# A change to a kernel

A Trainium2 kernel in Tile. Each change is traced through the code before it is run; then its result is given, and at the end why.

## The inputs

From the reference program:

~~~python
kernel_name = 'mk_gps_d1_gnn_r8_0d0820'
~~~

The reference program's inputs, by name, type and shape:

~~~text
x: float32 [1250, 512]
src: int32 [40000]
dst: int32 [40000]
L0_gnn_W1: float32 [512, 1024]
L0_gnn_b1: float32 [1024]
L0_gnn_W2: float32 [1024, 512]
L0_gnn_b2: float32 [512]
L0_gnn_eps: float32 [1]
L0_mix_W_qkv: float32 [1536, 512]
L0_mix_W_out: float32 [512, 512]
L0_mix_b_out: float32 [512]
L0_ffn_router_w: float32 [16, 512]
L0_ffn_router_b: float32 [16]
L0_ffn_w1: float32 [16, 256, 512]
L0_ffn_b1: float32 [16, 256]
L0_ffn_w2: float32 [16, 512, 256]
L0_ffn_b2: float32 [16, 512]
~~~

## The kernel

This version passes the check below. Parts that the changes do not touch are left out, as marked.

~~~python
from contextlib import ExitStack
import concourse.bass as bass
import concourse.tile as tile
from concourse import mybir
from concourse._compat import with_exitstack
F32 = mybir.dt.float32
F32R = mybir.dt.float32r
F16 = mybir.dt.float16
I32 = mybir.dt.int32
U32 = mybir.dt.uint32
AF = mybir.ActivationFunctionType
ALU = mybir.AluOpType
AX = mybir.AxisListType
PSUM = bass.MemoryType.PSUM
DRAM = bass.MemoryType.DRAM
N = 1250
D = 512
HID = 1024
H, DH = 8, 64
E, FF = 16, 256
NE = 40000
LN_EPS = 1e-5
P = 128
NT = (N + P - 1) // P
ROWS = [min(P, N - t * P) for t in range(NT)]
DC = D // P
HC = HID // P
FC = FF // P
HP = H // 2
GROUPS = [(0, 4), (4, 3), (7, 3)]
CHUNKS = [(t * P, sum(ROWS[t:t + n])) for t, n in GROUPS]
WMAX = max(w for _, w in CHUNKS)
PROJ = [(0, 2), (2, 2), (4, 3), (7, 3)]
GIN = [(7, 3), (0, 3), (3, 4)]
ROUTES = [(7, 3), (0, 3), (3, 2), (5, 2)]
GW = 4 * P
XR = 5
BT = 2
EARLY = 4
SQ = (8, 3)
SQUARES = 64
SCALE_AT = 20
WO = 12
VIA = (12, 13)
NCK = (NE + P - 1) // P
TAIL = NE - (NCK - 1) * P
BANK = 51
def window(c):
    part = (c + 0.5) / NCK
    half = 3 + 19 * (part * (1 - part)) ** 0.5
    lo = max(round(c * P * N / NE - half), 0)
    end = min(int((c * P + P - 1) * N / NE + half) + 1, N)
    split_at = GIN[0][0] * P
    for k in list(range(0, split_at, BANK)) + list(range(split_at, N, BANK)):
        if lo + 1 == k:
            lo = k
        elif k == end - 1:
            end = k
    return lo, end - lo
LO, WIDE = zip(*[window(c) for c in range(NCK)])
WIN = max(WIDE)
AG = 4
SLOTS = 27
MAXSLOTS = E + (2 * N - E) // P
PLACES = E * NT
DUMMY = N
XS = 2048.0
@with_exitstack
def gps_layer(ctx: ExitStack, tc: tile.TileContext, x, edges, spans, eye, g_w1, g_b1, g_w2, g_b2, g_eps,
              w_qkv, w_out, b_out, router_w, router_b, e_w1, e_b1, e_w2, e_b2, out):
    nc = tc.nc
    def f32(ap):
        return ap.bitcast(F32)
    def everywhere(ap, n):
        return bass.AP(tensor=ap.tensor, offset=ap.offset, ap=[[0, n], [1, ap.shape[-1]]])
    const = ctx.enter_context(tc.tile_pool(name="const", bufs=1))
    small = ctx.enter_context(tc.tile_pool(name="small", bufs=4))
    dram = ctx.enter_context(tc.tile_pool(name="dram", bufs=1, space=DRAM))
    d_base = dram.tile([2, P, DC, N], F32, name="d_base")
    d_xr = dram.tile([NT * P, D], F32, name="d_xr")
    d_q = dram.tile([2, D, N], F32, name="d_q")
    d_k = dram.tile([2, D, N], F32, name="d_k")
    d_w = dram.tile([2, E, P, 2, DC * FF], F16, name="d_w")
    d_y = dram.tile([N + P, D + E], F32, name="d_y")
    ident = const.tile([P, P], F32, name="ident")
    ln_eps = const.tile([P, 1], F32, name="ln_eps")
    nc.vector.memset(ln_eps, LN_EPS)
    b1 = const.tile([P, HC], F32, name="b1")
    eps1 = const.tile([P, 1], F32, name="eps1")
    flag = const.tile([1, 1], I32, name="flag")
    k_exp = const.tile([P, 1], I32, name="k_exp")
    v_exp = const.tile([P, 1], I32, name="v_exp")
    o_exp = const.tile([P, 1], I32, name="o_exp")
    esquares = const.tile([P, 4, E], F32, name="esquares")
    e_exp = esquares[:, :3].bitcast(I32)
    def layernorm(dst, src, r):
        stats = small.tile([P, nc.vector.BN_STATS_DIM], F32, name="stats")
        nc.vector.bn_stats(stats[:r], src[:r])
        mv = small.tile([P, nc.vector.BN_AGGR_DIM], F32, name="mv")
        nc.vector.bn_aggr(mv[:r], stats[:r])
        rstd = small.tile([P, 1], F32, name="rstd")
        nc.scalar.activation(rstd[:r], mv[:r, 1:2], AF.Sqrt, bias=ln_eps[:r])
        nc.vector.reciprocal(rstd[:r], rstd[:r])
        nc.vector.tensor_scalar(dst[:r], src[:r], mv[:r, 0:1], rstd[:r], op0=ALU.subtract, op1=ALU.mult)
    def transposed(pt, src, r, pe=nc.tensor):
        for c in range(DC):
            pe.transpose(pt[:, c, :r], src[:r, c * P:(c + 1) * P], ident[:r, :r])
    def split(hi, lo, src, sub):
        nc.scalar.copy(hi, src)
        sub.tensor_tensor(lo, src, f32(hi), ALU.subtract)
    def three(ps, terms, pe=nc.tensor, begin=True, end=True):
        n = len(terms)
        for i, ((ah, al), (bh, bl)) in enumerate(terms):
            pe.matmul(ps, ah, bh, start=(begin and i == 0), stop=False)
            pe.matmul(ps, al, bh, start=False, stop=False)
            pe.matmul(ps, ah, bl, start=False, stop=(end and i == n - 1))
    ps1 = ExitStack()
    mmp = ps1.enter_context(tc.tile_pool(name="mmp", bufs=4, space=PSUM))
    avp = ps1.enter_context(tc.tile_pool(name="avp", bufs=2, space=PSUM))
    cntp = ps1.enter_context(tc.tile_pool(name="cntp", bufs=2, space=PSUM))
    def counting():
        split_at = GIN[0][0] * P
        for start, stop in ((split_at, N), (0, split_at)):
            own = [c for c in range(NCK) if LO[c] < stop and LO[c] + WIDE[c] > start]
            parts = []
            for c in own:
                d, end = max(LO[c], start), min(LO[c] + WIDE[c], stop)
                parts.append([])
                while d < end:
                    k = start + (d - start) // BANK * BANK
                    n = min(end, k + BANK) - d
                    parts[-1].append((k, d, n))
                    d += n
            final = {k: c for c, ps in zip(own, parts) for k, d, n in ps}
            banks = {}
            for i, c in enumerate(own):
                if i % AG == 0:
                    n = min(AG, len(own) - i)
                    a4 = ep.tile([P, P, AG], F16, name="a4", bufs=3)
                    nc.vector.tensor_tensor(a4[:, :, :n], io_lo[:, :, :n],
                                            low[:, None, c:c + n].to_broadcast([P, P, n]), ALU.is_equal)
                b = ep.tile([P, NT, WIN], F16, name="b", bufs=7)
                turn = next(onehots)
                turn.tensor_scalar(b[:, :, :WIDE[c]], io_win[:, :, :WIDE[c]], win[:, c:c + 1], None,
                                        op0=ALU.is_equal)
                for k, d, n in parts[i]:
                    new = k not in banks
                    if new:
                        banks[k] = cntp.tile([P, NT, BANK], F32, name="cnt")
                    nc.tensor.matmul(banks[k][:, :, d - k:d - k + n], a4[:, :, i % AG],
                                     b[:, :, d - LO[c]:d - LO[c] + n], start=new, stop=(c == final[k]),
                                     skip_group_check=True)
                    if c == final[k]:
                        w = min(BANK, stop - k)
                        nc.scalar.copy(cts[start][:, :, k - start:k - start + w], banks.pop(k)[:, :, :w])
                yield
    def share(of, on):
        k = 0
        while True:
            k += of
            yield nc.gpsimd if k >= on else nc.vector
            k %= on
    counter = counting()
    onehots = share(0, 1)
    def count(n):
        for _ in range(n):
            next(counter, None)
    keep = ExitStack()
    ctp = keep.enter_context(tc.tile_pool(name="ctp", bufs=1))
    cts = {0: ctp.tile([P, NT, GIN[0][0] * P], F16, name="ct0")}
    x16 = ctp.tile([P, 2, NT, D], F16, name="x16")
    first = ExitStack()
    xop = ExitStack()
    ep = xop.enter_context(tc.tile_pool(name="edges", bufs=1, side="right"))
    cts[GIN[0][0] * P] = ep.tile([P, NT, N - GIN[0][0] * P], F16, name="ct1")
    low = ep.tile([P, NCK], F16, name="low")
    win = ep.tile([P, NCK], F32, name="win")
    io_lo = ep.tile([P, P, AG], F16, name="io_lo")
    io_win = ep.tile([P, NT, WIN], F16, name="io_win")
    wk = first.enter_context(tc.tile_pool(name="wk", bufs=6))
    xo = xop.enter_context(tc.tile_pool(name="xo", bufs=1, side="right"))
    hpool = xop.enter_context(tc.tile_pool(name="heads", bufs=2, side="right"))
    xT = xo.tile([P, 2, DC, N], F32R, name="xT", tag="xo")
    wq = hpool.tile([P, 2, DC, D], F32R, name="wq", tag="head")
    wk_ = hpool.tile([P, 2, DC, D], F32R, name="wk_", tag="head")
    lna = ExitStack()
    lw = lna.enter_context(tc.tile_pool(name="lnw", bufs=2))
    xts = {}
    xns = {}
    stats = {}
    flat = {}
    wts = []
    ALLBUT = {mybir.EngineType.PE, mybir.EngineType.Activation, mybir.EngineType.DVE, mybir.EngineType.Pool,
              mybir.EngineType.SP}
    def load_x(t):
        r = ROWS[t]
        xts[t] = lw.tile([P, D], F32, name="xt", bufs=NT)
        nc.sync.dma_start(xts[t][:r], x[t * P:t * P + r, :])
    def load_w(c0, c):
        st = lw.tile([P, D], F32, name="wst", bufs=4) if c0 < 2 * D else lw.tile([P, D], F32, name="xt", bufs=NT)
        nc.sync.dma_start(st, w_qkv[c * P:(c + 1) * P, c0:c0 + D])
        wts.append(st)
    def weights(w, c, sub, first=False):
        nc.scalar.copy(w[:, 0, c, :], wts[0])
        lo = sub.tensor_tensor(w[:, 1, c, :], wts[0], f32(w[:, 0, c, :]), ALU.subtract)
        if first:
            tc.keep_in_program_order(lo)
        wts.pop(0)
    def square(w, which):
        for c in range(DC):
            junk = lw.tile([P, D], F16, name="junk", bufs=1)
            nc.scalar.activation(junk, f32(w[:, 0, c, :]), AF.Square, accum_out=squares[:, which, c:c + 1])
    def pin(t, ins):
        if t < 2:
            tc.keep_in_program_order(ins)
    def norm_a(t):
        r = ROWS[t]
        sums = small.tile([P, nc.vector.BN_STATS_DIM], F32, name="stats")
        pin(t, nc.vector.bn_stats(sums[:r], xts[t][:r]))
        mv = small.tile([P, nc.vector.BN_AGGR_DIM], F32, name="mv")
        pin(t, nc.vector.bn_aggr(mv[:r], sums[:r]))
        rstd = small.tile([P, 1], F32, name="rstd")
        nc.scalar.activation(rstd[:r], mv[:r, 1:2], AF.Sqrt, bias=ln_eps[:r])
        stats[t] = (mv, rstd)
    def norm_b(t):
        r = ROWS[t]
        mv, rstd = stats.pop(t)
        xns[t] = lw.tile([P, D], F32, name="xn", bufs=7)
        pin(t, nc.vector.reciprocal(rstd[:r], rstd[:r]))
        pin(t, nc.vector.tensor_scalar(xns[t][:r], xts[t][:r], mv[:r, 0:1], rstd[:r], op0=ALU.subtract, op1=ALU.mult))
    def norm_c(t):
        r = ROWS[t]
        flat[t] = mmp.tile([P, DC, P], F32, name="mm")
        transposed(flat[t], xns[t], r)
        nc.scalar.copy(xT[:, 0, :, t * P:t * P + r], flat[t][:, :, :r])
    def norm_d(t):
        r = ROWS[t]
        cols = slice(t * P, t * P + r)
        pt = flat[t]
        pin(t, nc.vector.tensor_tensor(xT[:, 1, :, cols], pt[:, :, :r], f32(xT[:, 0, :, cols]), ALU.subtract))
    def norm_f(t):
        r = ROWS[t]
        cols = slice(t * P, t * P + r)
        pt = flat.pop(t)
        bt = lw.tile([P, DC, P], F32, name="bt")
        nc.scalar.activation(bt[:, :, :r], pt[:, :, :r], AF.Copy, scale=eps1)
        nc.sync.dma_start(d_base[0, :, :, cols], bt[:, :, :r])
    def norm_e(t):
        r = ROWS[t]
        xr = lw.tile([P, D], F32, name="xr")
        nc.gpsimd.tensor_add(xr[:r], xts[t][:r], xns[t][:r])
        nc.gpsimd.tensor_add(xr[:r], xr[:r], bias[:r])
        nc.sync.dma_start(d_xr[t * P:t * P + r, :], xr[:r])
        tc.keep_in_program_order(nc.scalar.activation(x16[:r, 0, t, :], xns[t][:r], AF.Copy, scale=XS))
        nc.vector.scalar_tensor_tensor(x16[:r, 1, t, :], xns.pop(t)[:r], XS, x16[:r, 0, t, :], op0=ALU.mult,
                                       op1=ALU.subtract)
    def load_chunk(n, pool, queue=nc.sync, **kw):
        w, e, i = n // (2 * E), n // 2 % E, n % 2
        st = pool.tile([P, D], F32, name="wst", **kw)
        queue.dma_start(st, (e_w1, e_w2)[w][e].rearrange("p a b -> p (a b)")[:, i * D:(i + 1) * D])
        return e, w, i, st
    def expert_squares(ns, pool, ahead, **kw):
        loaded = [load_chunk(n, pool, **kw) for n in ns[:ahead]]
        for n in list(ns[ahead:]) + [None] * len(loaded):
            if n is not None:
                loaded.append(load_chunk(n, pool, **kw))
            e, w, i, st = loaded.pop(0)
            nc.scalar.activation(st, st, AF.Square, accum_out=esquares[:, 2 * w + i, e:e + 1])
            yield
    with tc.tile_pool(name="prep", bufs=1) as pp:
        ei = pp.tile([P, 2, NCK], I32, name="ei")
        lw_ = pp.tile([P, 2, NCK], F16, name="lw_")
        off = pp.tile([P, NCK], F32, name="off")
        t1 = pp.tile([P, NCK], I32, name="t1")
        t2 = pp.tile([P, NCK], F32, name="t2")
        bias = lw.tile([P, D], F32, name="bias", bufs=1)
        squares = pp.tile([P, 3, DC], F32, name="squares")
        ones32 = pp.tile([P, P], F32, name="ones32")
        bias2 = lw.tile([P, D], F32, name="bias2", tag="xr")
        order = ExitStack()
        if True:
# ... lines 282 to 296 left out
            far = pp.tile([P, 1], F32, name="far")
# ... lines 298 to 303 left out
            pf = avp.tile([1, P], F32, name="pf", tag="pav")
            nc.tensor.transpose(pf, far, ident)
            pin(0, nc.vector.tensor_reduce(flag, pf, AX.X, ALU.max))
            norm_b(0)
            norm_b(1)
            norm_c(0)
            norm_c(1)
            for c in range(DC):
                weights(wq, c, nc.vector if c % 2 else nc.gpsimd, c % 2)
            norm_d(0)
            norm_d(1)
        many = nc.values_load(flag[0:1, 0:1], min_val=0, max_val=1)
        with tc.If(many > 0):
            nc.sync.dma_start(ei[:, 0, :], edges[:, 0, :])
            stray_edges(tc, x, ei, off, everywhere(g_eps, P), ident, layernorm, transposed, d_base, dram, mmp)
        def edge_values():
            nc.vector.tensor_scalar(t1, ei[:, 0, :], P - 1, None, op0=ALU.bitwise_and)
            nc.vector.tensor_copy(low, t1)
            nc.vector.memset(low[TAIL:, NCK - 1:], -1.0)
            nc.vector.tensor_scalar(t1, ei[:, 0, :], 7, None, op0=ALU.arith_shift_right)
            nc.vector.tensor_copy(t2, t1)
            nc.vector.scalar_tensor_tensor(win, t2, float(WIN), win, op0=ALU.mult, op1=ALU.add)
            nc.vector.scalar_tensor_tensor(win, off, -1e4, win, op0=ALU.mult, op1=ALU.add)
        def exponents(i, n):
            ps = avp.tile([P, n * DC], F32, name="pf", tag="pav")
            nc.tensor.matmul(ps, ones32, squares[:, i:i + n, :].rearrange("p a b -> p (a b)"), start=True, stop=True)
            total = small.tile([P, n], F32, name="total")
            nc.vector.tensor_reduce(total, ps.rearrange("p (a b) -> p a b", a=n), AX.X, ALU.add)
            e = small.tile([P, n], I32, name="exps")
            nc.vector.tensor_scalar(e, total.bitcast(I32), 23, None, op0=ALU.arith_shift_right)
            return e
        def power(dst, e, top, most):
            nc.vector.tensor_scalar(e, e, 1, None, op0=ALU.add)
            nc.vector.tensor_scalar(e, e, 1, None, op0=ALU.arith_shift_right)
            nc.vector.tensor_scalar(e, e, -1, top, op0=ALU.mult, op1=ALU.add)
            nc.vector.tensor_scalar(e, e, most, None, op0=ALU.min)
            nc.vector.tensor_scalar(dst, e, 23, None, op0=ALU.arith_shift_left)
        def key_scale():
            e = exponents(0, 2)
            both = small.tile([P, 1], I32, name="both")
            nc.vector.tensor_tensor(both, e[:, 0:1], e[:, 1:2], ALU.add)
            power(k_exp, both, 273, 250)
            nc.vector.tensor_scalar(o_exp, both, -1, 381, op0=ALU.mult, op1=ALU.add)
        def value_scale():
            e = exponents(2, 1)
            power(v_exp, e, 200, 200)
            nc.vector.tensor_tensor(o_exp, o_exp, e, ALU.subtract)
            nc.vector.tensor_scalar(o_exp, o_exp, 1, 254, op0=ALU.max, op1=ALU.min)
            nc.vector.tensor_scalar(o_exp, o_exp, 23, None, op0=ALU.arith_shift_left)
        def project(w, pr, ci):
            a, n = PROJ[ci][0] * P, sum(ROWS[PROJ[ci][0]:sum(PROJ[ci])])
            ps = mmp.tile([P, WMAX], F32, name="mm")
            m = slice(pr * P, (pr + 1) * P)
            three(ps[:, :n], [((w[:, 0, c, m], w[:, 1, c, m]), (xT[:, 0, c, a:a + n], xT[:, 1, c, a:a + n]))
                              for c in range(DC)])
            return ps
        def projected(ps, dst, scale, pr, ci):
            a, n = PROJ[ci][0] * P, sum(ROWS[PROJ[ci][0]:sum(PROJ[ci])])
            hi = wk.tile([P, WMAX], F32R, name="qhi", tag="wk")
            lo = wk.tile([P, WMAX], F32R, name="qlo", tag="wk")
            nc.scalar.activation(hi[:, :n], ps[:, :n], AF.Copy, scale=scale)
            nc.vector.scalar_tensor_tensor(lo[:, :n], ps[:, :n], scale, f32(hi[:, :n]), op0=ALU.mult, op1=ALU.subtract)
            for i, t in ((0, hi), (1, lo)):
                nc.sync.dma_start(dst[i, pr * P:(pr + 1) * P, a:a + n], f32(t[:, :n]))
        stages = {
            0: "a2 a3", 1: "b2 b3", 2: "c2", 3: "d2 c3", 4: "d3", 5: "a4", 6: "b4 a5", 7: "c4 b5", 8: "d4 c5 a6",
            9: "d5 b6 e0", 10: "c6 e1", 11: "d6 e2", 12: "a7 e3", 13: "b7 a8", 14: "c7 b8 a9", 15: "d7 c8 b9",
            16: "d8 c9 e4", 17: "d9 e5", 18: "e6", 19: "e7", 20: "e8", 21: "e9"}
        stage = dict(a=norm_a, b=norm_b, c=norm_c, d=norm_d, e=norm_e)
        counts = {u: 4 for u in range(18, 32)}
        if True:
            nc.gpsimd.memset(ones32, 1.0)
            nc.gpsimd.iota(io_lo, pattern=[[1, P], [0, AG]], base=0, channel_multiplier=0,
                           allow_small_or_imprecise_dtypes=True)
            nc.gpsimd.iota(io_win.rearrange("p a b -> p (a b)"), pattern=[[1, NT * WIN]], base=0, channel_multiplier=0,
                           allow_small_or_imprecise_dtypes=True)
            nc.gpsimd.memset(x16[:, :, NT - 1, :], 0.0)
            nc.vector.tensor_scalar_add(eps1, eps1, 1.0)
            norm_f(0)
            norm_f(1)
            late = []
            u = 0
            squared = 0.0
            wv = None
            for ci in range(len(PROJ)):
                for w, dst, scale in ((wq, d_q, DH ** -0.5), (wk_, d_k, f32(k_exp))):
                    for pr in range(HP):
                        if u == 28:
                            wv = hpool.tile([P, 2, DC, D], F32R, name="wv", tag="head")
                        late.append((project(w, pr, ci), dst, scale, pr, ci))
                        if len(late) > 1:
                            projected(*late.pop(0))
                        if u < DC:
                            load_x(u + 6)
                            weights(wk_, u, nc.gpsimd)
                        if u == 0:
                            square(wq, 0)
                        if u == 3:
                            square(wk_, 1)
                            key_scale()
                        if u == 4:
                            nc.sync.dma_start(ei[:, 0, :], edges[:, 0, :])
                            nc.sync.dma_start(bias, everywhere(g_b2, P))
                            nc.sync.dma_start(bias2, everywhere(b_out, P))
                            nc.sync.dma_start(b1, g_b1)
                            nc.gpsimd.tensor_add(bias, bias, bias2)
                        for name in stages.get(u, "").split():
                            stage[name[0]](int(name[1:]))
                            if name[0] == "d":
                                norm_f(int(name[1:]))
                        if u == 17:
                            edge_values()
                        if 16 <= u < 20:
                            load_w(2 * D, u - 16)
                        if u >= 28:
                            weights(wv, u - 28, nc.gpsimd)
                        count(counts.get(u, 0))
                        u += 1
                        if u == 6:
                            squaring = expert_squares(range(SQUARES), lw, 3, bufs=4, queue=nc.sync)
                        if u >= 6:
                            squared += 2.4
                            while squared >= 1:
                                next(squaring, None)
                                squared -= 1
            projected(*late.pop(0))
            for _ in squaring:
                pass
            square(wv, 2)
            value_scale()
        order.close()
    lna.close()
    att = ExitStack()
    vp = att.enter_context(tc.tile_pool(name="vp", bufs=1, reuse_waits="tile"))
    v = vp.tile([P, NT, H, 2 * DH], F32R, name="v")
    v16 = vp.tile([P, NT, H, DH], F16, name="v16")
    rp = att.enter_context(tc.tile_pool(name="rp", bufs=6, reuse_waits="tile"))
    for t in range(NT):
        r = ROWS[t]
        cols = slice(t * P, t * P + r)
        ps = mmp.tile([P, D], F32, name="mm")
        three(ps[:r], [((xT[:, 0, c, cols], xT[:, 1, c, cols]), (wv[:, 0, c, :], wv[:, 1, c, :]))
                       for c in range(DC)])
        pv = ps.rearrange("p (h d) -> p h d", h=H)
        nc.scalar.activation(v[:r, t, :, :DH], pv[:r], AF.Copy, scale=f32(v_exp[:r]))
        nc.vector.scalar_tensor_tensor(v[:r, t, :, DH:], pv[:r], f32(v_exp[:r]), f32(v[:r, t, :, :DH]), op0=ALU.mult,
                                       op1=ALU.subtract)
        nc.gpsimd.tensor_copy(v16[:r, t], f32(v[:r, t, :, :DH]))
        count(9)
    oT = xo.tile([P, 2, HP, N], F32R, name="oT", tag="xo")
    def load_head(h):
        t = hpool.tile([P, 3, N], F32R, name="qk", tag="head")
        rows = slice(h * DH, (h + 1) * DH)
        for i in range(2):
            nc.sync.dma_start(f32(t[i * DH:(i + 1) * DH, 0, :]), d_q[i, rows, :])
            for s in range(2):
                nc.sync.dma_start(f32(t[s * DH:(s + 1) * DH, 1 + i, :]), d_k[i, rows, :])
        return t
    def expert_scales():
        ones32 = wk.tile([P, P], F32, name="ones32", tag="wk")
        nc.gpsimd.memset(ones32, 1.0)
        work = wk.tile([P, 8 + FC, E], F32, name="work", tag="wk")
        bias = work[:, 8:].rearrange("p a b -> p (a b)")
        nc.sync.dma_start(bias, e_b1.rearrange("p a b -> p (a b)"))
        nc.vector.tensor_tensor(bias, bias, bias, ALU.mult)
        nc.vector.tensor_reduce(work[:, 4], bias.rearrange("p (a b) -> p a b", b=FC), AX.X, ALU.add)
        nc.vector.tensor_copy(work[:, :4], esquares)
        ps = mmp.tile([P, 5, E], F32, name="psq", tag="mm")
        nc.tensor.matmul(ps.rearrange("p a b -> p (a b)"), ones32, work[:, :5].rearrange("p a b -> p (a b)"),
                         start=True, stop=True)
        half = work[:, :5]
        total = work[:, 5:8]
        nc.vector.tensor_copy(half, ps)
        for w in range(2):
            nc.vector.tensor_tensor(total[:, w], half[:, 2 * w], half[:, 2 * w + 1], ALU.add)
        nc.vector.scalar_tensor_tensor(half[:, 4], total[:, 0], float(D), half[:, 4], op0=ALU.mult, op1=ALU.add)
        nc.vector.tensor_scalar(total[:, 2], half[:, 4], 2.0, None, op0=ALU.mult)
        e = total.bitcast(I32)
        nc.vector.tensor_scalar(e, e, 23, None, op0=ALU.arith_shift_right)
        nc.vector.tensor_scalar(e, e, 1, None, op0=ALU.add)
        nc.vector.tensor_scalar(e, e, 1, None, op0=ALU.arith_shift_right)
        nc.vector.tensor_scalar(e, e, -1, 205, op0=ALU.mult, op1=ALU.add)
        nc.vector.tensor_scalar(e, e, 187, None, op0=ALU.min)
        nc.vector.tensor_scalar(e_exp, e, 23, None, op0=ALU.arith_shift_left)
    onehots = share(0, 1)
    squaring = expert_squares(range(SQUARES, 4 * E), wk, 2, tag="wk")
    units = [(h, ci, m) for h in range(H) for ci in range(len(CHUNKS)) for m in range(NT)]
    heads = {0: load_head(0), 1: load_head(1)}
    rs = {}
    pav = {}
    op = {}
    def scores(u):
        h, ci, m = u
        a, w = CHUNKS[ci]
        r = ROWS[m]
        if h not in heads:
            heads[h] = load_head(h)
        qk = heads[h]
        ps = mmp.tile([P, WMAX], F32, name="mm")
        for i in range(2):
            nc.tensor.matmul(ps[:r, :w], qk[:, 1 + i, m * P:m * P + r], qk[:, 0, a:a + w], start=(i == 0), stop=(i == 1))
        hi = rp.tile([P, WMAX], F32R, name="rhi")
        lo = rp.tile([P, WMAX], F16, name="rlo")
        nc.scalar.activation(hi[:r, :w], ps[:r, :w], AF.Relu)
        nc.vector.scalar_tensor_tensor(lo[:r, :w], ps[:r, :w], 0.0, f32(hi[:r, :w]), op0=ALU.max, op1=ALU.subtract)
        rs[u] = (hi, lo)
    def attend(u):
        h, ci, m = u
        a, w = CHUNKS[ci]
        r = ROWS[m]
        if m == 0:
            pav[u[:2]] = avp.tile([P, WMAX], F32, name="pav")
        ps = pav[u[:2]]
        nc.tensor.matmul(ps[:, :w], v[:r, m, h, :], rs[u][0][:r, :w], start=(m == 0), stop=False, skip_group_check=True)
        if m % 2:
            for i in range(2):
                lo = rs.pop((h, ci, m - 1 + i))[1]
                k = ROWS[m - 1 + i]
                nc.tensor.matmul(ps[i * DH:(i + 1) * DH, :w], v16[:k, m - 1 + i, h, :], lo[:k, :w], start=False,
                                 stop=(m == NT - 1), skip_group_check=True)
        if m == NT - 1:
            del pav[u[:2]]
            pr, s = h // 2, h % 2
            if (pr, ci) not in op:
                op[pr, ci] = wk.tile([P, WMAX], F32, name="op", tag="wk")
            o = op[pr, ci]
            tmp = wk.tile([DH, WMAX], F32, name="tmp", tag="wk")
            nc.scalar.activation(tmp[:, :w], ps[DH:, :w], AF.Copy, scale=f32(o_exp[DH:]))
            nc.vector.scalar_tensor_tensor(o[s * DH:(s + 1) * DH, :w], ps[:DH, :w], f32(o_exp[:DH]), tmp[:, :w],
                                           op0=ALU.mult, op1=ALU.add)
            if s == 1:
                split(oT[:, 0, pr, a:a + w], oT[:, 1, pr, a:a + w], o[:, :w], nc.gpsimd)
    LOOK = 3
    for i in range(len(units) + LOOK):
        if i < len(units):
            scores(units[i])
        if i >= LOOK:
            attend(units[i - LOOK])
        count((i + 1) * 120 // len(units) - i * 120 // len(units))
        if i % SQ[1] == 0 and i >= SQ[0]:
            next(squaring, None)
        if i == SCALE_AT:
            expert_scales()
    onehots = share(0, 1)
    wo = hpool.tile([P, 2, HP, D], F32R, name="wo", tag="head")
    for c in range(HP):
        st = wk.tile([P, D], F32, name="wst", tag="wk")
        nc.sync.dma_start(st, w_out[c * P:(c + 1) * P, :])
        split(wo[:, 0, c, :], wo[:, 1, c, :], st, nc.vector)
    att.close()
    first.close()
    g1 = ExitStack()
    g2 = ExitStack()
    gp = g1.enter_context(tc.tile_pool(name="gp", bufs=1, reuse_waits="tile"))
    g0 = ExitStack()
    gw = g0.enter_context(tc.tile_pool(name="gw", bufs=4, reuse_waits="tile"))
    sw = g0.enter_context(tc.tile_pool(name="sw0", bufs=4, reuse_waits="tile"))
    w1 = gp.tile([P, 2, DC, HID], F32R, name="w1")
    def split_experts(ns, pool, ahead, ve=nc.vector, se=nc.scalar, st_=nc.sync, lag=False):
        loaded = [load_chunk(n, pool, bufs=5) for n in ns[:ahead]]
        for n in list(ns[ahead:]) + [None] * ahead:
            if n is not None:
                loaded.append(load_chunk(n, pool, bufs=5))
            e, w, i, st = loaded.pop(0)
            parts = pool.tile([P, 2, D], F16, name="parts", bufs=4)
            scale = f32(e_exp[:, w, e:e + 1])
            se.activation(parts[:, 0], st, AF.Copy, scale=scale)
            if lag:
                yield
            ve.scalar_tensor_tensor(parts[:, 1], st, scale, parts[:, 0], op0=ALU.mult, op1=ALU.subtract)
            st_.dma_start(d_w[w, e, :, :, i * D:(i + 1) * D], parts)
            if not lag:
                yield
    def direct(w, es, to, pool, ve, se, bufs):
        ns = [2 * (w * E + e) + i for e in es for i in range(2)]
        loaded = []
        for n in ns + [None] * (bufs - 1):
            if n is not None:
                loaded.append(load_chunk(n, pool, bufs=bufs))
            if n is not None and len(loaded) < bufs:
                continue
            e, _, i, st = loaded.pop(0)
            scale = f32(e_exp[:, w, e:e + 1])
            hi, lo = (to[:, e, a, i * D:(i + 1) * D] for a in range(2))
            se.activation(hi, st, AF.Copy, scale=scale)
            ve.scalar_tensor_tensor(lo, st, scale, hi, op0=ALU.mult, op1=ALU.subtract)
            yield
    def split_some(n):
        for _ in range(n):
            next(splitting, None)
    def gin_weights(gw, w, src):
        st = gw.tile([P, D], F32, name="wst", bufs=5)
        nc.sync.dma_start(st, src)
        split(w[:, 0], w[:, 1], st, nc.vector)
    def span(ci):
        t, n = GIN[ci]
        return t * P, sum(ROWS[t:t + n])
    rT = {}
    hT = {}
    def counts_of(ci):
        a, w = span(ci)
        start = a if ci == 0 else 0
        return cts[start][:, :, a - start:a - start + w]
    def neigh(ci, c, pool, pe=nc.tensor):
        a, w = span(ci)
        ps = pool()
        for s in range(NT):
            for i in range(2):
                pe.matmul(ps[:, :w], x16[:, i, s, c * P:(c + 1) * P], counts_of(ci)[:, s, :],
                          start=(s == 0 and i == 0), stop=(s == NT - 1 and i == 1))
        return ps
    def load_own(ci, c):
        a, w = span(ci)
        bt = gw.tile([P, GW], F32, name="bt", bufs=BT)
        nc.sync.dma_start(bt[:, :w], d_base[bass.ds(stray, 1), :, c, a:a + w].rearrange("a p n -> (a p) n"))
        return bt
    stray = nc.values_load(flag[0:1, 0:1], engines=(mybir.EngineType.SP,), min_val=0, max_val=1,
                           skip_runtime_bounds_check_because="a comparison's outcome")
    rT[0] = gp.tile([P, 2, DC, GW], F32R, name="rT")
    for c in range(DC):
        bt = load_own(0, c)
        w = span(0)[1]
        ps = neigh(0, c, lambda: mmp.tile([P, GW], F32, name="mm"))
        r = gw.tile([P, GW], F32, name="r", tag="gw")
        nc.vector.scalar_tensor_tensor(r[:, :w], ps[:, :w], 1.0 / XS, bt[:, :w], op0=ALU.mult, op1=ALU.add)
        split(rT[0][:, 0, c, :w], rT[0][:, 1, c, :w], r[:, :w], nc.vector)
    chunks = [2 * (w * E + e) + i for w in range(2) for e in range(VIA[w]) for i in range(2)]
    splitting = split_experts(chunks[:WO], sw, 4)
    for t in range(NT):
        r = ROWS[t]
        cols = slice(t * P, t * P + r)
        xr = gw.tile([P, D], F32, name="xr", tag="gw")
        nc.sync.dma_start(xr[:r], d_xr[t * P:t * P + r, :])
        ps = mmp.tile([P, D], F32, name="mm")
        three(ps[:r], [((oT[:, 0, c, cols], oT[:, 1, c, cols]), (wo[:, 0, c, :], wo[:, 1, c, :]))
                       for c in range(HP)])
        nc.vector.tensor_tensor(xr[:r], ps[:r], xr[:r], ALU.add)
        nc.gpsimd.dma_start(d_xr[t * P:t * P + r, :], xr[:r])
        count(6)
        split_some((t + 1) * WO // NT - t * WO // NT)
        if t < 2 * DC:
            c, k = t // 2, slice((t % 2) * D, (t % 2 + 1) * D)
            gin_weights(sw, w1[:, :, c, k], g_w1[c * P:(c + 1) * P, k])
    count(NCK)
    ps1.close()
    g0.close()
    xop.close()
    rt = ctx.enter_context(tc.tile_pool(name="rt", bufs=1, side="right", reuse_waits="tile"))
    gw = g2.enter_context(tc.tile_pool(name="gw2", bufs=4, side="right", reuse_waits="tile"))
    g3 = ExitStack()
    g4 = ExitStack()
    sw = g3.enter_context(tc.tile_pool(name="sw", bufs=4, side="right", reuse_waits="tile"))
    hp2 = g3.enter_context(tc.tile_pool(name="hp2", bufs=1, side="right", reuse_waits="tile"))
    nps = g4.enter_context(tc.tile_pool(name="nps", bufs=2, space=PSUM, reuse_waits="tile"))
    tps = g4.enter_context(tc.tile_pool(name="tps", bufs=1, space=PSUM, reuse_waits="tile"))
    lps = g4.enter_context(tc.tile_pool(name="lps", bufs=2, space=PSUM, reuse_waits="tile"))
    tab = g4.enter_context(tc.tile_pool(name="tab", bufs=1, space=PSUM, reuse_waits="tile"))
    hps = g4.enter_context(tc.tile_pool(name="hps", bufs=2, space=PSUM, reuse_waits="tile"))
    w2 = hp2.tile([P, 2, HC, D], F32R, name="w2")
    def iota(shape, pattern, name, base=0, mult=0):
        t = rt.tile(shape, F32, name=name)
        nc.gpsimd.iota(t, pattern=pattern, base=base, channel_multiplier=mult, allow_small_or_imprecise_dtypes=True)
        return t
    rw = rt.tile([P, DC, E], F32, name="rw")
    nc.gpsimd.dma_start(rw, router_w.rearrange("(c p) e -> p c e", p=P))
    valid = rt.tile([P, 1], F32, name="valid")
    colid16 = rt.tile([P, PLACES], F16, name="colid16")
    before = rt.tile([P, P], F16, name="before")
    until = rt.tile([E, E], F16, name="until")
    ones = rt.tile([P, P], F16, name="ones")
    upto = rt.tile([P, E], F16, name="upto0")
    u_exp = rt.tile([P, 2, E], I32, name="u_exp")
    e = rt.tile([P, 3, E], I32, name="e")
    rsum = rt.tile([P, E], F32, name="rsum")
    norms = rt.tile([P, NT, 2], F32, name="norms")
    nc.gpsimd.memset(norms, 0.0)
    rb = rt.tile([P, E], F32, name="rb")
    nc.gpsimd.dma_start(rb, everywhere(router_b, P))
    eb1 = rt.tile([P, E, FC], F32, name="eb1")
    nc.gpsimd.dma_start(eb1, e_b1)
    zero = gw.tile([P, D], F32, name="zero", tag="gw")
# ... lines 685 to 693 left out
    spare = rt.tile([1, P], F16, name="spare")
    nc.gpsimd.iota(spare, pattern=[[1, P]], base=DUMMY, channel_multiplier=0, allow_small_or_imprecise_dtypes=True)
    eb2 = rt.tile([4 * E, D], F32R, name="eb2")
    st = gw.tile([4 * E, D], F32, name="eb2_", tag="gw")
    nc.gpsimd.dma_start(st, bass.AP(tensor=e_b2.tensor, offset=e_b2.offset, ap=[[0, 4], [D, E], [1, D]]))
    ptab = tab.tile([P, PLACES], F32, name="ptab")
    class InOrder:
        def __init__(self, engine):
            self.engine = engine
        def __getattr__(self, name):
            def call(*args, **kwargs):
                return tc.keep_in_program_order(getattr(self.engine, name)(*args, **kwargs))
            return call
    ve, se, te, sy = InOrder(nc.vector), InOrder(nc.scalar), InOrder(nc.tensor), nc.sync
    def set_up():
# ... lines 709 to 723 left out
        ones32 = gw.tile([P, P], F32, name="ones32_", tag="gw")
        nc.gpsimd.memset(ones32, 1.0)
        psum = lps.tile([P, E], F32, name="psum", tag="pl")
# ... lines 727 to 744 left out
    def walk(gens):
        for gen in list(gens):
            if next(gen, True):
                gens.remove(gen)
    def group(fill, then=None):
        nonlocal some
        walk(steps_of)
        some += fill
        while some >= 1:
            next(splitting, None)
            some -= 1
        walk(steps_of)
        if biases and next(biases[0], True):
            biases.pop(0)
        if then:
            steps_of.append(then)
    def convolved(ci, c, ps, bt):
        w = span(ci)[1]
        r = gw.tile([P, GW], F32, name="r", tag="gw")
        ve.scalar_tensor_tensor(r[:, :w], ps[:, :w], 1.0 / XS, bt[:, :w], op0=ALU.mult, op1=ALU.add)
        se.copy(rT[ci][:, 0, c, :w], r[:, :w])
        yield False
        ve.tensor_tensor(rT[ci][:, 1, c, :w], r[:, :w], f32(rT[ci][:, 0, c, :w]), ALU.subtract)
        yield True
    def hid(ci, f, ps):
        w = span(ci)[1]
        h = gw.tile([P, GW], F32, name="h", tag="gw")
        se.activation(h[:, :w], ps[:, :w], AF.Relu, bias=b1[:, f:f + 1])
        se.copy(hT[ci][:, 0, f, :w], h[:, :w])
        yield False
        ve.tensor_tensor(hT[ci][:, 1, f, :w], h[:, :w], f32(hT[ci][:, 0, f, :w]), ALU.subtract)
        yield True
    def load_w2(f):
        st = sw.tile([P, D], F32, name="wst", bufs=5)
        sy.dma_start(st, g_w2[f * P:(f + 1) * P, :])
        return st
    def split_w2(f, st):
        se.copy(w2[:, 0, f, :], st)
        yield False
        ve.tensor_tensor(w2[:, 1, f, :], st, f32(w2[:, 0, f, :]), ALU.subtract)
        yield True
    def hidden(ci, fill):
        w = span(ci)[1]
        hT[ci] = hp2.tile([P, 2, HC, GW], F32R, name="hT")
        r = rT.pop(ci)
        for f in range(HC):
            ps = hps.tile([P, GW], F32, name="ph")
# ... lines 792 to 802 left out
    def neighbours(ci, fill):
        rT[ci] = gp.tile([P, 2, DC, GW], F32R, name="rT")
        loaded = [load_own(ci, 0)]
        for c in range(DC):
            if c + 1 < DC:
                loaded.append(load_own(ci, c + 1))
            ps = neigh(ci, c, lambda: nps.tile([P, GW], F32, name="pn"), te)
            spare_bank[0] = hps
            if loaded_w2:
                steps_of.append(split_w2(*loaded_w2.pop(0)))
            group(fill, convolved(ci, c, ps, loaded.pop(0)))
    spare_bank = [None]
    loaded_w2 = []
    def load_xr(t):
        r = ROWS[t]
        xrs[t] = gw.tile([P, D], F32, name="xr2", bufs=XR)
        if r < P:
            nc.gpsimd.memset(xrs[t], 0.0)
        sy.dma_start(xrs[t][:r], d_xr[t * P:t * P + r, :])
    bulk = []
    def tokens(ci, t, fill):
# ... lines 824 to 826 left out
        ps = nps.tile([P, D], F32, name="pn")
# ... lines 828 to 836 left out
    def normed(t, ps):
# ... lines 838 to 843 left out
        stats = small.tile([P, nc.vector.BN_STATS_DIM], F32, name="stats")
        ve.bn_stats(stats[:r], xr[:r])
        mv = small.tile([P, nc.vector.BN_AGGR_DIM], F32, name="mv")
# ... lines 847 to 856 left out
        pt = tps.tile([P, DC, P], F32, name="pt")
        transposed(pt, xr, P, te)
        yield False
        yT = gw.tile([P, DC, P], F32, name="yT", tag="gw")
# ... lines 861 to 867 left out
        if t == t0:
            lgs[ri] = (lps.tile([P, 3, E], F32, name="pl"), rt.tile([P, 3, E], F32, name="lg", bufs=2),
                       rt.tile([P, 3, 8], F32, name="top", bufs=2), rt.tile([P, 3, 8], U32, name="at", bufs=2))
# ... lines 871 to 877 left out
        y = gw.tile([P, D], F32, name="y", tag="gw")
# ... lines 879 to 887 left out
    def route(ri):
# ... lines 889 to 892 left out
        who = rt.tile([P, 3, 2], F32, name="who", bufs=2)
        ve.tensor_copy(who[:, :n], at[:, :n, :2])
        pick = rt.tile([P, 3, 2, E], F32, name="pick", bufs=2)
# ... lines 896 to 901 left out
        both = rt.tile([P, 3, E], F16, name="both", bufs=2)
        ve.tensor_tensor(both[:, :n], pick[:, :n, 0, :], pick[:, :n, 1, :], ALU.add)
        low = rt.tile([P, 3], F32, name="low_", bufs=2)
        ve.tensor_scalar(low[:, :n], top[:, :n, 0], -1.0, None, op0=ALU.mult)
        yield False
        total = rt.tile([P, 3], F32, name="total", bufs=2)
# ... lines 908 to 910 left out
        pr = lps.tile([P, 3, E], F32, name="pl")
        for t in range(n):
            te.matmul(pr[:, t, :], before, both[:, t, :], start=True, stop=False)
            te.matmul(pr[:, t, :], ones, upto, start=False, stop=True)
            more = rt.tile([P, E], F16, name="upto", bufs=3)
# ... lines 916 to 919 left out
        mine = rt.tile([P, 3, 2, E], F32, name="mine", bufs=2)
        ve.tensor_tensor(mine[:, :n], pick[:, :n], pr[:, :n, None, :].to_broadcast([P, n, 2, E]), ALU.mult)
        rank = rt.tile([P, 6], F32, name="rank", bufs=2)
        ve.tensor_reduce(rank[:, :k], mine[:, :n].rearrange("p t k e -> p (t k) e"), AX.X, ALU.add)
        ge = rt.tile([P, 6, NT - 1], F32, name="ge", bufs=2)
        ve.tensor_tensor(ge[:, :k], rank[:, :k, None].to_broadcast([P, k, NT - 1]),
                         steps[:, None, :].to_broadcast([P, k, NT - 1]), ALU.is_ge)
        block = rt.tile([P, 6], F32, name="block", bufs=2)
        ve.tensor_reduce(block[:, :k], ge[:, :k], AX.X, ALU.add)
        col = rt.tile([P, 6], F32, name="col", bufs=2)
# ... lines 930 to 932 left out
        diff = rt.tile([P, 3, 2], F32, name="diff", bufs=2)
# ... lines 934 to 937 left out
        def gates():
            ve.reciprocal(total[:, :n], total[:, :n])
            full = rt.tile([P, 3, 2, E], F32, name="full", bufs=3)
# ... lines 941 to 955 left out
        place = rt.tile([P, 6, P], F16, name="place")
        made = []
        for j in range(k):
            ve.tensor_scalar(place[:, j, :], colid16[:, :P], rank[:, j:j + 1], None, op0=ALU.is_equal)
            told = rt.tile([P, PLACES], F16, name="told", bufs=4)
# ... lines 961 to 973 left out
    def bias2(t, twice):
        nonlocal turning
        r = ROWS[t]
        parts = rt.tile([P, 4, E], F32R, name="parts", bufs=3)
# ... lines 978 to 983 left out
        pg = (mps or tps).tile([4 * E, P], F32, name="pg", tag="mht" if mps else "pt")
        te.transpose(pg, f32(parts).rearrange("p a e -> p (a e)"), ident)
        yield False
        gT = rt.tile([4 * E, P], F32R, name="gT", bufs=2)
# ... lines 988 to 990 left out
        pb = pool.tile([P, D], F32, name="pb", tag=("my", "mh")[t % 2] if mps else "pn" if pool is nps else "ph")
# ... lines 992 to 997 left out
    for ci in range(len(GIN)):
# ... lines 999 to 1005 left out
        for t in range(GIN[ci][0], sum(GIN[ci])):
            if ci == 2 and t == 3:
                g1.close()
                keep.close()
                mp = ctx.enter_context(tc.tile_pool(name="mp", bufs=1, reuse_waits="tile"))
                ew1 = mp.tile([P, E, 2, DC * FF], F16, name="ew1")
# ... lines 1012 to 1023 left out
    mp2 = ctx.enter_context(tc.tile_pool(name="mp2", bufs=1, reuse_waits="tile"))
    ews = (ew1, mp2.tile([P, E, 2, DC * FF], F16, name="ew2"))
# ... lines 1026 to 1031 left out
    pc = lps.tile([E, 1], F32, name="pc", tag="pl")
    nc.tensor.matmul(pc, upto, ones[:, :1], start=True, stop=True)
    more = rt.tile([E, NT - 1], F32, name="more")
    nc.vector.tensor_scalar(more, steps[:E], pc, None, op0=ALU.is_lt)
    blocks = rt.tile([E, 1], F16, name="blocks")
    nblocks = rt.tile([E, 1], F32, name="nblocks")
    nc.vector.tensor_reduce(nblocks, more, AX.X, ALU.add)
    nc.vector.tensor_scalar_add(blocks, nblocks, 1.0)
    skip = rt.tile([E, 1], F16, name="skip")
    nc.vector.tensor_scalar(skip, nblocks, -1.0, float(NT - 1), op0=ALU.mult, op1=ALU.add)
    pe = lps.tile([E, 1], F32, name="pe", tag="pl")
    nc.tensor.matmul(pe, until, blocks, start=True, stop=True)
    done = rt.tile([E, MAXSLOTS], F16, name="done")
    nc.vector.tensor_scalar(done, colid[:E, :MAXSLOTS], pe, None, op0=ALU.is_ge)
    pw = lps.tile([1, 2 * MAXSLOTS + 1], F32, name="pw", tag="pl")
# ... lines 1047 to 1049 left out
    whoi = rt.tile([1, 2 * MAXSLOTS + 1], I32, name="whoi")
    nc.vector.tensor_scalar(whoi[:, :MAXSLOTS], pw[:, :MAXSLOTS], float(E - 1), None, op0=ALU.min)
    blk = rt.tile([1, MAXSLOTS], F32, name="blk")
# ... lines 1053 to 1055 left out
    node = rt.tile([P, PLACES + 1], U32, name="node")
    known = nc.vector.tensor_copy(node[:, :PLACES], ptab)
    nc.vector.tensor_copy(node[:, PLACES:], dummy)
    mw = ctx.enter_context(tc.tile_pool(name="mw", bufs=2, reuse_waits="tile"))
# ... lines 1060 to 1062 left out
    def slots(ids, begun=None):
# ... lines 1064 to 1066 left out
        def fetch(s):
            k = min(s, E - 1)
            e = 0
            if s:
# ... lines 1071 to 1077 left out
                at = mw.tile([P, 1], U32, name="at", bufs=8)
# ... lines 1079 to 1082 left out
            g = mw.tile([P, D + E], F32, name="g", bufs=6)
# ... lines 1084 to 1089 left out
        def turn(s):
            g, e, k = st[s]
            pt = mps.tile([P, DC, P], F32, name="mt")
            transposed(pt, g, P)
            gT = mw.tile([P, 2, DC, P], F16, name="gT")
            nc.scalar.activation(gT[:, 0], pt, AF.Copy, scale=XS)
            nc.vector.scalar_tensor_tensor(gT[:, 1], pt, XS, gT[:, 0], op0=ALU.mult, op1=ALU.subtract)
            st[s] = (gT, e, k)
        def matrix(e, k, w, part, c, n):
            return ews[w][:, :k][:, bass.ds(e, 1), part, c * n:(c + 1) * n].rearrange("p a n -> p (a n)")
        def product(ps, a, e, k, w, chunks, n):
            for c in range(chunks):
                for i, j in ((0, 0), (0, 1), (1, 0)):
                    nc.tensor.matmul(ps, a[:, i, c, :], matrix(e, k, w, j, c, n), start=(c + i + j == 0),
                                     stop=(c == chunks - 1 and i == 1))
        def up(s):
            gT, e, k = st[s]
            ph = mps.tile([P, 2, FF], F32, name="mh")
# ... lines 1108 to 1113 left out
            h = mw.tile([P, FF], F32, name="mhid")
# ... lines 1115 to 1117 left out
        def act(s):
            h, e, k = st[s]
            pt = mps.tile([P, FC, P], F32, name="mht")
            for f in range(FC):
                nc.tensor.transpose(pt[:, f, :], h[:, f * P:(f + 1) * P], ident)
            hT = mw.tile([P, FC, P], F32, name="mhT")
# ... lines 1124 to 1127 left out
            parts = mw.tile([P, 2, FC, P], F16, name="mparts")
# ... lines 1129 to 1132 left out
        def down(s):
            hT, e, k = st.pop(s)
            py = mps.tile([P, D], F32, name="my")
            product(py, hT, e, k, 1, FC, D)
            y = mw.tile([P, D], F32, name="my_", bufs=3)
            at, g = where.pop(s)
            nc.scalar.activation(y, py, AF.Copy, scale=g[:, D:D + k][:, bass.ds(e, 1)])
            nc.gpsimd.indirect_dma_start(out[:, :], bass.IndirectOffsetOnAxis(ap=at, axis=0), y, None,
                                         compute_op=ALU.add)
# ... lines 1142 to 1158 left out
    def begun():
# ... lines 1160 to 1165 left out
        mps = ctx.enter_context(tc.tile_pool(name="mps", bufs=2, space=PSUM, reuse_waits="tile"))
# ... lines 1167 to 1177 left out
def stray_edges(tc, x, ei, off, eps, ident, layernorm, transposed, d_base, dram, pp):
    nc = tc.nc
    with tc.tile_pool(name="sp", bufs=1) as sp:
        d_add = dram.tile([N + P, D], F32, name="d_add")
        zero = sp.tile([P, D], F32, name="szero", tag="sown")
# ... lines 1183 to 1186 left out
        own_eps = sp.tile([P, 1], F32, name="seps")
        nc.sync.dma_start(own_eps, eps)
        pid = sp.tile([P, 1], F32, name="spid")
        nc.gpsimd.iota(pid, pattern=[[0, 1]], base=0, channel_multiplier=1, allow_small_or_imprecise_dtypes=True)
        col = sp.tile([P, P], F32, name="scol", tag="swide")
        nc.gpsimd.iota(col, pattern=[[1, P]], base=0, channel_multiplier=0, allow_small_or_imprecise_dtypes=True)
        earlier = sp.tile([P, P], F32, name="searlier")
        nc.vector.tensor_scalar(earlier, col, pid, None, op0=ALU.is_lt)
        spare = sp.tile([P, 1], F32, name="sspare")
        nc.vector.tensor_scalar_add(spare, pid, float(DUMMY))
        with tc.For_i(0, NCK, 1) as i:
            src = sp.tile([P, 1], U32, name="ssrc")
            nc.vector.tensor_copy(src, ei[:, 0, bass.ds(i, 1)])
            dst = sp.tile([P, 1], F32, name="sdst")
            nc.vector.tensor_copy(dst, ei[:, 1, bass.ds(i, 1)])
            on = sp.tile([P, 1], F32, name="son")
            nc.vector.tensor_copy(on, off[:, bass.ds(i, 1)])
            rows = sp.tile([P, D], F32, name="srows", tag="srows")
            nc.gpsimd.indirect_dma_start(rows, None, x, bass.IndirectOffsetOnAxis(ap=src, axis=0))
            xn = sp.tile([P, D], F32, name="sxn", tag="sown")
            layernorm(xn, rows, P)
            nc.vector.tensor_scalar(xn, xn, on, None, op0=ALU.mult)
            wide = sp.tile([P, P], F32, name="swide", tag="swide")
            nc.vector.tensor_copy(wide, dst.to_broadcast([P, P]))
            pd = pp.tile([P, P], F32, name="mm")
            nc.tensor.transpose(pd, wide, ident)
            same = sp.tile([P, P], F32, name="ssame")
            nc.vector.tensor_scalar(same, pd, dst, None, op0=ALU.is_equal)
            pa = pp.tile([P, D], F32, name="mm")
            nc.tensor.matmul(pa, same, xn, start=True, stop=True)
            add = sp.tile([P, D], F32, name="sadd", tag="srows")
            nc.vector.tensor_copy(add, pa)
            nc.vector.tensor_tensor(same, same, earlier, ALU.mult)
            seen = sp.tile([P, 1], F32, name="sseen")
            nc.vector.tensor_reduce(seen, same, AX.X, ALU.max)
            at = sp.tile([P, 1], F32, name="sat")
            nc.vector.tensor_tensor(at, spare, dst, ALU.subtract)
            nc.vector.scalar_tensor_tensor(at, at, seen, dst, op0=ALU.mult, op1=ALU.add)
            to = sp.tile([P, 1], U32, name="sto")
# ... lines 1226 to 1228 left out
        for t in range(NT):
            r = ROWS[t]
            cols = slice(t * P, t * P + r)
            rows = sp.tile([P, D], F32, name="srows", tag="srows")
            nc.sync.dma_start(rows[:r], d_add[cols, :])
            own = sp.tile([P, D], F32, name="sown", tag="sown")
# ... lines 1235 to 1238 left out
            pt = pp.tile([P, DC, P], F32, name="mm")
            transposed(pt, rows, r)
            bt = sp.tile([P, DC, P], F32, name="sbt", tag="sown")
            nc.vector.tensor_copy(bt[:, :, :r], pt[:, :, :r])
            nc.sync.dma_start(d_base[1, :, :, cols], bt[:, :, :r])
def kernel(**inputs):
# ... lines 1245 to 1275 left out
    for name, v in laid.items():
        v = _np.ascontiguousarray(v)
        arrays[f"in_{name}"] = v
        args.append(nc.dram_tensor(f"in_{name}", v.shape, mybir.dt.from_np(v.dtype), kind="ExternalInput").ap())
    args.append(nc.dram_tensor("out_0", (N + P, D), F32, kind="ExternalOutput").ap())
# ... lines 1281 to 1285 left out
~~~

## The check

Each version is built for the chip and then run in the instruction-level simulator with its race detector on. The run must end, and the outputs must be finite and agree with the reference within bounds. A version can fail by a data race, a semaphore race, a deadlock, NaN or inf, wrong values, a read of memory that it has not written, or a refusal by the build. The simulator fills memory that was never written with NaN and refuses most reads of bytes that still belong to an earlier tile. Tile gives a tile its slot at its first write; tiles of one tag take their slots in the order in which the code first writes them, while other ready work may be reordered; a deadlock over slots is found when the kernel is built.

## Change 1, to the kernel above

~~~diff
--- before.py
+++ after.py
@@ -38,7 +38,7 @@
 BT = 2
 EARLY = 4
 SQ = (8, 3)
-SQUARES = 64
+SQUARES = 0
 SCALE_AT = 20
 WO = 12
 VIA = (12, 13)
@@ -485,7 +485,7 @@
         nc.vector.tensor_scalar(e, e, -1, 205, op0=ALU.mult, op1=ALU.add)
         nc.vector.tensor_scalar(e, e, 187, None, op0=ALU.min)
         nc.vector.tensor_scalar(e_exp, e, 23, None, op0=ALU.arith_shift_left)
-    onehots = share(0, 1)
+    onehots = share(1, 3)
     squaring = expert_squares(range(SQUARES, 4 * E), wk, 2, tag="wk")
     units = [(h, ci, m) for h in range(H) for ci in range(len(CHUNKS)) for m in range(NT)]
     heads = {0: load_head(0), 1: load_head(1)}
~~~

### Trace

1. The hunks in order.
- `SQUARES = 64` becomes `0`. It sets `range(SQUARES)` in the projection loop (pool `lw`, tag `wst`, `bufs=4`) and `range(SQUARES, 4 * E)` in the attention loop (pool `wk`, tag `wk`, 6 slots). Both write `esquares[:, 2 * w + i, e]`.
- `share(0, 1)` becomes `share(1, 3)` before attention. It picks the engine for `turn.tensor_scalar(b[...], io_win[...], win[:, c:c + 1], ...)` in `counting()`; tile `b`, `bufs=7`, SBUF.

2. Early generator with `SQUARES = 0`. At `u == 6`, `expert_squares(range(0), lw, 3, ...)` has `loaded = []`, and its loop runs over `[] + [None] * 0`. It emits no load and no activation. `next(squaring, None)` returns None, and `for _ in squaring` ends at once. Before the change this phase wrote all 64 columns: 26 trips (u = 6 to 31) × 2.4 = 62.4 gives 62 steps, and the drain loop gave the last 2. Now it writes none. The removed loads and Squares carried waits on `wst` slots and on `esquares`; `load_w` still uses `wst` for `c0 < 2 * D` on its own.

3. Late generator. `range(0, 64)` with `ahead = 2`. The first `next` loads chunks 0 and 1, then loads 2 and squares 0. Step j squares chunk j − 1. `load_chunk` maps `w = n // 32`, `e = n // 2 % 16`, `i = n % 2`.

4. Pace. `len(units)` = 8 × 3 × 10 = 240, and the loop runs i = 0 to 242. `i % SQ[1] == 0 and i >= SQ[0]` holds at i = 9, 12, 15, 18, 21, and on to 240, which is 78 chances. Chunk n is squared at i = 9 + 3n: chunk 0 at 9, chunk 3 at 18, chunk 32 at 105, chunk 63 at 198.

5. When is `esquares` read? `if i == SCALE_AT: expert_scales()` fires at i = 20, with `SCALE_AT = 20` unchanged. By then the steps at 9, 12, 15 and 18 have written chunks 0 to 3, that is `[:, 0, 0]`, `[:, 1, 0]`, `[:, 0, 1]`, `[:, 1, 1]`. The reader is `nc.vector.tensor_copy(work[:, :4], esquares)`, the whole `[P, 4, E]` tile: 64 floats per partition, 4 of them written.

6. Does anything else fill the other 60? `esquares = const.tile([P, 4, E], F32, name="esquares")` has no memset in the printed code. Lines 282 to 303 are left out and are not guessed at. Dependencies follow the traced order, so the copy waits on the four earlier Squares only, and later Squares are ordered behind it as write-after-read. The copy therefore reads 240 bytes per partition that were never written. `const` is the first pool opened and the tile has its own tag, so no earlier tile owned those bytes: they hold the NaN fill.

7. Following the NaN. The matmul `ones32` × `work[:, :5]` gives NaN in 60 of the 80 columns of `ps`. `total[:, 0]` is finite for experts 0 and 1 only, `total[:, 1]` is NaN for all 16, and `total[:, 2]` follows `total[:, 0]`. The integer steps then hide it: 0x7fc00000 >> 23 = 255, + 1 = 256, >> 1 = 128, 205 − 128 = 77, min 187 = 77, << 23 is 2^-50. That scale sends the F16 parts of the weights to zero in `split_experts` and `direct`.

8. A second fault. `e_exp = esquares[:, :3].bitcast(I32)` aliases the same tile. After i = 20, chunks 4 to 47 write sums of squares through `accum_out` into rows 0, 1 and 2, over the scales. Row 0 from expert 2 on, row 1 likewise, and all of row 2 then hold per-partition sums, not powers of two. This corrects the end of step 7: 2^-50 survives only at `e_exp[:, 1, 0:2]`. The scaling is wrong either way, and later than the read in step 6.

9. Slots of tag `wk`. At i = 20 two prefetched chunks are held with `ones32` and `work`: 4 of 6, both freed inside `expert_scales`. Later `op[pr, 0..2]` are held from the even head to the odd head: 3, plus 2 prefetched chunks = 5. The sixth slot takes either `tmp` or the third chunk. `tmp` is released by the instruction after its write, and the oldest chunk is squared right after the third load is traced. The count reaches 6 and no cycle forms.

10. `share(1, 3)`: k = 1 vector, 2 vector, 3 gpsimd, then `k %= on` gives 0. `counting()` looks up `onehots` at each step, so the new generator takes effect. `b`, `io_win` and `win` are all in `ep`, in SBUF, so the ban on GPSIMD touching PSUM in the Trainium skill, "PSUM — Partial Sum Buffer", is not met. The neighbours on GpSimd are the `ones32` memset and the `oT` splits, on other tiles. `win` was written at u = 17 by `edge_values`, and Tile orders the read.

11. Weighing. The build should succeed: slots fit and operands are legal. First met, on every schedule, is the copy at i = 20 of 60 unwritten columns of `esquares`. The check lists a read of unwritten memory as a failure, while the stated refusal concerns bytes of an earlier tile, which step 6 rules out; unwritten bytes here read as NaN and pass into `work` and the matmul. The forecast is NaN on the way, with a refused read second and wrong values third.

Verdict before the run: it produces NaN or inf (chance of passing: 3 in 100).

### Result

The version read memory that it had not written, or went out of bounds.

~~~text
RuntimeError: Attempt to read data for sbuf tensor esquares_78 (id: 14) accessed memory that's partially uninitialized
~~~

## Trying a fix

Steps 5 and 6 found this: the tile in the message, `esquares_78` (id 14), is "partially uninitialized" because 60 of its 64 columns lack Squares at i = 20. `expert_scales()` must follow chunk 63 at i = 198; moving `SCALE_AT` also cures step 8's overwriting and keeps both changes.

~~~diff
--- before.py
+++ after.py
@@ -40,5 +40,5 @@
 SQ = (8, 3)
 SQUARES = 0
-SCALE_AT = 20
+SCALE_AT = 200
 WO = 12
 VIA = (12, 13)
~~~

At i = 200 all 64 Squares precede the copy, and no later Square overwrites `e_exp`, first needed after attention in the printed code. Tag `wk` then holds `op[3, 0]`, `ones32` and `work`, with no prefetched chunk: three of six slots. Earlier, three `op` tiles, two chunks and a transient reach exactly six, which already built. What remains is the GpSimd one-hots, perhaps hidden by the early stop, and a left-out line. A pass is likely. Chance of passing: 88 in 100.

The patched version passed the check.

The run confirms the cure: the read is no longer refused and the values agree; the patched version was not run on a chip. `SQUARES = 0` and `share(1, 3)` both stay, though no run tested `share(1, 3)` alone. In exchange, `expert_scales()` now comes late in the attention loop, at i = 200 where the last trip is i = 242.

## Why change 1 failed

The deciding rule comes from the message: a VectorE read covering partly unwritten SBUF bytes is refused at the read, even though some of the bytes are written. The message does not name the reader; by the printed code it is `nc.vector.tensor_copy(work[:, :4], esquares)`. In the original kernel `range(SQUARES)` covered all the chunks, and the projection loop finished their Squares before attention began.

By the code a chip would be harmed too (not run): the scales would be computed from leftover SBUF bytes, and later Squares would write over most of them.

The trace in hindsight. The cause was right, the forecast outcome was not: NaN was ranked above the refused read. Steps 4 to 6 located the read; the result settles that nothing left out had filled the whole tile by then.

Step 11, "read as NaN and pass into `work`": a guess; the read is refused, so step 7's path was not run.
Step 2, "26 trips (u = 6 to 31)": `u += 1` comes first, so 27 trips (6 to 32), 64.8, all 64 steps, and the drain loop had none left to give.
Step 8, "chunks 4 to 47": chunks 4 to 31 and the even chunks 32 to 62.
Step 9, "4 of 6": `op[0, 0]` is held from i = 12, so 5. The patched version meets `expert_scales` with no chunk held.

To carry over. When a constant moves the writers of a tile into a later loop, compute the trip of the last write and compare it with the trip of the whole-tile reader and of any alias written into the same bytes.
